# A change to a kernel

A Trainium2 kernel in raw Bass. Each change is traced through the code before it is run; then its result is given, and at the end why.

## The inputs

From the reference program:

~~~python
kernel_name = 'mk_xattn_ffn_d2_seqx_r8_34bc14'
~~~

The reference program's inputs, by name, type and shape:

~~~text
x: float32 [1, 1024, 128]
ctx_1024: float32 [1, 6404, 128]
mask_BxS2_ik0: int32 [1, 6404]
L0_xattn_Wq: float32 [128, 128]
L0_xattn_bq: float32 [128]
L0_xattn_Wk: float32 [128, 128]
L0_xattn_bk: float32 [128]
L0_xattn_Wv: float32 [128, 128]
L0_xattn_bv: float32 [128]
L0_ffn_norm_scale: float32 [128]
L0_ffn_wg: float32 [128, 16]
L0_ffn_bg: float32 [16]
L0_ffn_w1: float32 [16, 128, 256]
L0_ffn_b1: float32 [16, 256]
L0_ffn_w2: float32 [16, 128, 128]
L0_ffn_b2: float32 [16, 128]
L1_xattn_ln_l_w: float32 [128]
L1_xattn_ln_l_b: float32 [128]
L1_xattn_ln_c_w: float32 [128]
L1_xattn_ln_c_b: float32 [128]
L1_xattn_Wq: float32 [128, 1024]
L1_xattn_Wkv: float32 [128, 2048]
L1_xattn_Wo: float32 [1024, 128]
L1_xattn_bo: float32 [128]
L1_ffn_Wg: float32 [128, 8]
L1_ffn_We: float32 [8, 128, 128]
~~~

## The kernel

This version passes the check below. Parts that the changes do not touch are left out, as marked.

~~~python
import math
from contextlib import ExitStack
import concourse.bass as bass
from concourse import mybir
F32 = mybir.dt.float32
F16 = mybir.dt.float16
BF16 = mybir.dt.bfloat16
I32 = mybir.dt.int32
ALU = mybir.AluOpType
ACT = mybir.ActivationFunctionType
AX = mybir.AxisListType
P = 128
SQ = 1024
# ... lines 14 to 16 left out
KC = -(-SK // 512)
KT4 = 4 * KC
KPAD = KT4 * P
LAST = SK - (KT - 1) * P
D = 128
H = 16
W0 = 8
QUADS = H // 4
D1 = 64
VW = 2 * D1 + 1
VW0 = 2 * W0 + 1
# ... lines 28 to 39 left out
SA = 16.0
SW = 256.0
SCORE = SA * SA
# ... lines 43 to 48 left out
ENTRY_SPREAD = 0.98 * SPREAD / 2 * SCORE / W0
C_ID = 0
C_ROWSEL = C_ID + P
C_NLOW_K = C_ROWSEL + 4
C_NLOW_Q = C_NLOW_K + 1
C_ADD_K = C_NLOW_Q + 1
C_ADD_Q = C_ADD_K + 1
# ... lines 56 to 59 left out
C_N = C_VROW + 1
# ... lines 61 to 66 left out
def build(nc, x, ctx, ctx_t, mask, consts, mask_sel, w0, b0, bv0, norm_scale, wg0, bg0, ew0, b2,
          ln1, w1, wo, bo, wg1, we1, out):
    with ExitStack() as stack:
# ... lines 70 to 73 left out
        def sem(name):
            return stack.enter_context(nc.semaphore(name))
        cst = sb("cst", [P, C_N], F32)
        cn_hi = sb("cn_hi", [P, KPAD], F16)
        cn_lo = sb("cn_lo", [P, KPAD], F16)
        probs = sb("probs", [P, 2, SQ], F32)
        xres = sb("xres", [P, QT, D], F32)
        xhat = sb("xhat", [P, QT, D], F32)
        small = sb("small", [P, 1792], F32)
# ... lines 83 to 92 left out
        cT_hi = r.take(KPAD, F16)
        cT_lo = r.take(KPAD, F16)
        v0_at = r.at
        v0 = r.take(KT4 * H * (VW0 + 1), F16).rearrange("p (t h w) -> p t h w", h=H, w=VW0 + 1)
        w0_hi = r.take(2 * 512 + D, F16)
        w0_lo = r.take(2 * 512 + D, F16)
        xT_hi = r.take(SQ, F16)
        xT_lo = r.take(SQ, F16)
        msel = r.take(KC * P, F16)[0:KC, :]
        mask_rows = r.take(512, F16)[0:KC, :]
# ... lines 103 to 105 left out
        ks = r.take(QUADS * KPAD, F16).rearrange("p (g n) -> p g n", g=QUADS)
        assert r.at <= ARENA
        r = Region(arena, ks_at)
        c_raw = r.take(KT4 * D).rearrange("p (t d) -> p t d", d=D)
        cT = r.take(KPAD)
        r = Region(arena, qz_at)
        xb = r.take(2 * 512).rearrange("p (b n) -> p b n", b=2)
        yf = r.take(2 * 512).rearrange("p (b n) -> p b n", b=2)
# ... lines 114 to 118 left out
        probs0 = [probs[:, 0, :], probs[:, 1, :], r.take(SQ), r.take(SQ)]
        plow0 = [r.take(SQ, F16), r.take(SQ, F16)]
        w0f = probs[:, :, :].rearrange("p b n -> p (b n)")[:, 0:2 * 512 + D]
        kf = probs[:, :, :].rearrange("p b (c n) -> p (b c) n", n=512)
        qtmp = xhat[:, 0:4, :].rearrange("p t d -> p (t d)").bitcast(F16)
        mp = probs[:, :, :].rearrange("p b n -> p (b n)")[:, 0:KC * H * QT].rearrange(
# ... lines 125 to 133 left out
        xn = r.take(QT * D).rearrange("p (t d) -> p t d", d=D)
        gT = r.take(SQ)[0:E0, :]
        b2s = r.take(D)[0:E0, :]
        nscale = r.take(D)
        wg0s = r.take(E0)
        bg0s = r.take(E0)
        bos = r.take(D)
# ... lines 141 to 147 left out
        wos = r.take(8 * D).rearrange("p (c n) -> p c n", c=8)
        we1s = r.take(E1 * D)
        xT1 = r.take(SQ)
        bo1 = r.take(D)
# ... lines 152 to 158 left out
        probs1 = [probs[:, 0, :], probs[:, 1, :], r.take(SQ), r.take(SQ)]
# ... lines 160 to 175 left out
        b0s = r.take(2 * QUADS)
        qkcol = r.take(2 * QUADS)
# ... lines 178 to 196 left out
        bvs = r.take(D)
        ln1s = r.take(4)
        ln1c = r.take(4)
# ... lines 200 to 202 left out
        qbound = r.take(QUADS)
# ... lines 204 to 209 left out
        ident = cst[:, C_ID:C_ID + P]
        def rowsel(j):
            return cst[:, C_ROWSEL + j:C_ROWSEL + j + 1]
        S = psum("S", [P, 2, SQ], F32)
        A = psum("A", [P, 4, 512], F32)
        S4 = S[:, :, :].rearrange("p b (c n) -> p (b c) n", n=512)
        T4 = A[:, :, :]
        M4 = [S4[:, 0:2, :], S4[:, 2:4, :], T4[:, 0:2, :], T4[:, 2:4, :]]
# ... lines 218 to 220 left out
        ld_ctx_t = sem("ld_ctx_t")
# ... lines 222 to 230 left out
        dve_step = sem("dve_step")
        pool_step = sem("pool_step")
        w0_split = sem("w0_split")
        var_ready = sem("var_ready")
        std_ready = sem("std_ready")
        hat_ready = sem("hat_ready")
        hatT_ready = sem("hatT_ready")
        hatT_copied = sem("hatT_copied")
        latf_ready = sem("latf_ready")
        cT_hi_ready = sem("cT_hi_ready")
# ... lines 241 to 247 stand in the diff
        k0_hi = sem("k0_hi")
        k0_done = sem("k0_done")
        v0_psum = sem("v0_psum")
        v0_done = sem("v0_done")
        v0_hi = sem("v0_hi")
        v0_ones = sem("v0_ones")
        q0_psum = sem("q0_psum")
        q0_f = sem("q0_f")
        q0_done = sem("q0_done")
        bounds_ready = sem("bounds_ready")
# ... lines 258 to 260 left out
        mx_read = sem("mx_read")
# ... lines 262 to 308 left out
        PIECE = KPAD // 4
        block = stack.enter_context(nc.Block())
        @block.sync
        def _(sp):
            sp.dma_start(cst[:, :], consts).then_inc(ld_cst, 16)
# ... lines 314 to 325 left out
            with sp.Fori(0, E0 // EWBUF - 1) as i:
# ... lines 327 to 330 left out
            for dst, src in ((wos, wo), (we1s, we1), (bo1, bo), (wg1s, wg1)):
                sp.dma_start(dst, src).then_inc(ld_end, 16)
            sp.wait_ge(out_ready, 1)
            sp.dma_start(out.rearrange("(t p) d -> p t d", p=P), xres[:, :, :]).then_inc(stored, 16)
            sp.wait_ge(stored, 16)
        @block.gpsimd
        def _(pool):
            steps = [0]
            def step(ins):
                steps[0] += 1
# ... lines 341 to 346 stand in the diff
            step(nc.gpsimd.tensor_scalar(w1f, w1f, SW, None, ALU.mult))
            step(nc.gpsimd.tensor_copy(w1_hi, w1f))
            nc.gpsimd.tensor_tensor(w1_lo, w1f, w1_hi, ALU.subtract).then_inc(w1_split, 1)
            pool.sem_inc(proj_done, 3)
            def low(n, o, f, h):
                pool.wait_ge(proj_done, n + 3)
                pool.wait_ge(proj_read, n + 2)
                nc.gpsimd.tensor_tensor(o, f, h, ALU.subtract).then_inc(proj_done, 1)
            def slots1(h, b, c, u, first=None, last=False):
                n = h * PROJ + 3 * c + (2 if first is None else first)
                flat = proj_f.rearrange("p b n -> p (b n)")
                if u < 2:
                    k = k1[D1:P, b, bass.ds(512 * c + 256 * u, 256)]
                    low(n + u, k, proj_f[D1:P, u, :], k)
                elif u == 2 and not last:
                    v = v1[b][:, bass.ds(4 * c, 4), :]
                    low(n + 2, v[:, :, 0:D1], proj_f[:, 2, :].rearrange("p (t w) -> p t w", w=D1), v[:, :, D1:2 * D1])
                elif u == 2:
# ... lines 365 to 367 left out
                    nc.gpsimd.tensor_tensor(v[:, :, 0:D1], proj_f[:, 2, 0:2 * D1].rearrange("p (t w) -> p t w", w=D1),
                                            v[:, :, D1:2 * D1], ALU.subtract).then_inc(v1_last, 1)
                    pool.wait_ge(v1_last, h + 1)
                    v = v1[b][0:LAST, 4 * c + 2, :]
                    nc.gpsimd.tensor_tensor(v[:, 0:D1], proj_f[0:LAST, 2, 2 * D1:3 * D1], v[:, D1:2 * D1],
                                            ALU.subtract).then_inc(proj_done, 1)
                elif first is not None:
                    q = slice(first * 512, first * 512 + 512)
                    low(n + 3, q1_lo[:, b, q], flat[:, 0:512], q1_hi[:, b, q])
            def output1(h):
# ... lines 378 to 383 left out
                nc.gpsimd.tensor_tensor(acc_s, acc_f[:, :, 0:D1], acc_f[:, :, D1:2 * D1], ALU.add)\
# ... lines 385 to 387 left out
                nc.gpsimd.tensor_tensor(o1[:, :, bass.ds(D1 * h, D1)], acc_s,
                                        rec.unsqueeze(2).to_broadcast([P, QT, D1]), ALU.mult).then_inc(head_done, 1)
            def projections1(h, b, out_head=None):
# ... lines 391 to 395 left out
                with pool.Fori(2, KC - 1) as c:
# ... lines 397 to 405 left out
            with pool.Fori(1, H // 2 - 1) as pair:
# ... lines 407 to 415 left out
        def _(act):
            for dst, src, s in ((w0f, w0, ld_w0), (b0s, b0, ld_b0), (bvs, bv0, ld_b0),
                                (mask_i, mask, ld_mask), (msel_f, mask_sel, ld_mask), (cT, ctx_t, ld_ctx_t)):
                act.dma_start(dst, src).then_inc(s, 16)
            act_sqrt(act, 1, xstd, xvar)
            act.wait_ge(hatT_ready, 1)
            nc.scalar.activation(xT_hi, S[:, 0, :], ACT.Copy, scale=SA).then_inc(hatT_copied, 1)
            act.wait_ge(ld_ctx_t, 16)
            for i in range(4):
                nc.scalar.activation(cT_hi[:, i * PIECE:(i + 1) * PIECE], cT[:, i * PIECE:(i + 1) * PIECE],
                                     ACT.Copy, scale=SA).then_inc(cT_hi_ready, 1)
            act_sqrt(act, 2, cstd, cvar)
            act.sem_inc(yf_ready, 2)
# ... lines 429 to 463 stand in the diff
                    for u in range(4):
                        g = 4 * n + u
                        act.wait_ge(scores_ready[0], g + 1)
# ... lines 467 to 472 stand in the diff
            with act.Else():
                attention0(0, KC)
            act_sqrt(act, 3, xstd, xvar)
            act_sqrt(act, 4, xstd, xvar)
            act.wait_ge(hatT_ready, 2)
            nc.scalar.copy(fT, S[:, 0, :]).then_inc(hatT_copied, 1)
            act.wait_ge(gmax_done, 1)
            nc.scalar.activation(gate[:, :, :], lg[:, :, :], ACT.Exp).then_inc(gexp_done, 1)
            act.wait_ge(gateT_ready, 1)
            nc.scalar.copy(gT, S[0:E0, 0, :]).then_inc(gateT_copied, 1)
            nc.scalar.preload_act_table(ACT.Sigmoid)
            with act.Fori(0, E0 // EWBUF) as i:
                for b in range(EWBUF):
# ... lines 486 to 488 left out
                    nc.scalar.activation(fa[b % 2], S[:, 0, :], ACT.Identity, bias=ewb[:, b, 3 * P:3 * P + 1])\
                        .then_inc(a_raw, 1)
                    act.wait_ge(s_ready, e + 1)
                    nc.scalar.activation(fb[b % 2], S[:, 1, :], ACT.Identity, bias=ewb[:, b, 3 * P + 1:3 * P + 2])\
                        .then_inc(h_read, 1)
                    act.wait_ge(a_ready, e + 1)
                    nc.scalar.activation(fsig[b % 2], fa[b % 2], ACT.Sigmoid, scale=ALPHA).then_inc(sig_ready, 1)
# ... lines 496 to 498 left out
            nc.scalar.activation(probs[:, 0, :], S[:, 0, :], ACT.Identity, bias=ln1c[:, 1:2],
                                 scale=ln1c[:, 0:1]).then_inc(latf_ready, 1)
            nc.scalar.preload_act_table(ACT.Exp)
            def evacuate(n, out_hi, scale, width, at, bank, rows=P):
                act.wait_ge(proj_psum, n + 1)
                src = T4[0:rows, bank, 0:width]
                f = proj_f[0:rows, :, :].rearrange("p b n -> p (b n)")[:, at:at + width]
                nc.scalar.activation(out_hi, src if len(out_hi.shape) == 2 else src.rearrange(
                    "p (t w) -> p t w", w=D1), ACT.Copy, scale=scale).then_inc(proj_hi, 1)
                nc.scalar.activation(f, src, ACT.Copy, scale=scale).then_inc(proj_read, 1)
            def k1_slot(n, c, half, b, bank):
                act.wait_ge(proj_done, n + 3 - half)
                evacuate(n, k1[:, b, bass.ds(512 * c + 256 * half, 256)], 1.0 / SW, 256, 256 * half,
                         bank)
            def v1_slot(n, c, b, last, bank):
                act.wait_ge(proj_done, n + 1)
                if not last:
                    evacuate(n, v1[b][:, bass.ds(4 * c, 4), D1:2 * D1], 1.0 / SW, 4 * D1, 512, bank)
# ... lines 517 to 519 left out
                nc.scalar.activation(o[:, 4 * c:4 * c + 2, D1:2 * D1], T4[:, bank, 0:2 * D1].rearrange(
                    "p (t w) -> p t w", w=D1), ACT.Copy, scale=1.0 / SW)
                nc.scalar.activation(o[0:LAST, 4 * c + 2, D1:2 * D1], T4[0:LAST, bank, 2 * D1:3 * D1], ACT.Copy,
                                     scale=1.0 / SW).then_inc(proj_hi, 1)
                nc.scalar.activation(proj_f[:, 2, 0:3 * D1], T4[:, bank, 0:3 * D1], ACT.Copy,
                                     scale=1.0 / SW).then_inc(proj_read, 1)
            def q1_slot(n, half, b, bank):
                act.wait_ge(proj_done, n + 3)
                evacuate(n, q1_hi[:, b, half * 512:half * 512 + 512], 1.0 / SW, 512, 0, bank)
# ... lines 529 to 537 left out
            def exp1(g, u):
                act.wait_ge(scores_ready[1], g + 1)
                act.wait_ge(pv_done[1], g + 1)
                nc.scalar.activation(probs1[u % 4], S[:, u % 2, :], ACT.Exp, bias=shift1,
                                     scale=1.0 / (SCORE * math.sqrt(D1))).then_inc(exp_done[1], 1)
            def copy_sums(h):
                act.wait_ge(pv_done[1], (h + 1) * KT4 + 4)
                act.wait_ge(head_done, h + 1)
                for k in range(3):
                    q = slice(3 * k, min(3 * k + 3, QT))
                    w = (q.stop - q.start) * VW
                    last = nc.scalar.copy(acc_f[:, q, :], T4[:, k, 0:w].rearrange("p (q w) -> p q w", w=VW))
                last.then_inc(acc_copied, 1)
            def head1(h, hb, first_head=False, last_head=False):
                def chunk(c, first=None, last=False):
# ... lines 553 to 559 left out
                chunk(0, 0)
                chunk(1, 1)
                with act.Fori(2, KC - 1) as c:
                    chunk(c)
                chunk(KC - 1, last=True)
            act.sem_inc(exp_done[1], 2)
# ... lines 566 to 569 left out
            with act.Fori(2, KC - 1) as c:
# ... lines 571 to 578 left out
            with act.Fori(1, H // 2 - 1) as pair:
# ... lines 580 to 591 left out
            nc.scalar.activation(gate1[:, :, :], lg1[:, :, :], ACT.Exp).then_inc(gexp_done, 1)
        @block.tensor
        def _(pe):
# ... lines 595 to 605 left out
            pe.wait_ge(hatT_copied, 2)
            pe.sem_inc(tr_done, 2)
            def ctx_transposes(c, b):
                pe.wait_ge(xb_ready, c + 1)
                pe.wait_ge(yf_ready, c + 1)
                for u in range(4):
                    last = nc.tensor.transpose(S4[:, b, u * P:(u + 1) * P], xb[:, b, u * P:(u + 1) * P], ident)
                last.then_inc(tr_done, 1)
            with pe.Fori(0, KC // 2) as i:
                for b in range(2):
# ... lines 616 to 641 stand in the diff
                w = slice(g * P, (g + 1) * P)
                for half in range(2):
                    n = slice(half * 512, half * 512 + 512)
                    last = split_product(S[:, g % 2, n], w0_hi[:, w], w0_lo[:, w], xT_hi[:, n], xT_lo[:, n])
# ... lines 646 to 652 stand in the diff
            for j in range(4):
# ... lines 654 to 659 stand in the diff
                            pe.wait_ge(mx_read, (h * NC + c) * 4 + k + 1)
                            for m in range(2):
                                last = nc.tensor.matmul(M4[k][:, m, :], qz[:, h, (2 * k + m) * P:(2 * k + m + 1) * P],
                                                        ks[:, h // 4, bass.ds(512 * (C0 + c), 512)], start=True, stop=True)
                            last.then_inc(mx_psum, 1)
                for n in range(8):
                    pe.wait_ge(maxsel_ready, n + 1)
                    if n >= 4:
                        pe.wait_ge(maxT_read, n - 3)
                    for u in range(4):
                        last = nc.tensor.transpose(S4[:, n % 4, u * P:(u + 1) * P], maxsel[:, n % 2, u, :], ident)
                    last.then_inc(maxT_ready, 1)
                def scores0(g, u, quad, h, t):
                    pe.wait_ge(exp_done[0], g + 1)
                    for half in range(2):
                        last = nc.tensor.matmul(S[:, u % 2, half * 512:half * 512 + 512], ks[:, quad, bass.ds(P * t, P)],
                                                qz[:, h, half * 512:half * 512 + 512], start=True, stop=True)
                    last.then_inc(scores_ready[0], 1)
                def pv0(g, u, h, t, a):
                    pe.wait_ge(low_ready[0], g + 1)
                    for q in range(QT):
                        o = T4[:, a, q * VW0:(q + 1) * VW0]
                        nc.tensor.matmul(o, hi(probs0[u], q), v0[:, t, h, 0:VW0], start=False, stop=False,
                                         skip_group_check=True)
                        last = nc.tensor.matmul(o[:, W0:VW0], plow0[u % 2][:, q * P:(q + 1) * P], v0[:, t, h, W0:VW0],
                                                start=False, stop=False, skip_group_check=True)
# ... lines 686 to 692 stand in the diff
                def quad0(quad, last_quad):
                    for j in range(4):
                        h = quad * 4 + j
                        def chunk(c, last):
                            for u in range(4):
                                g = 4 * (h * NC + c) + u
                                t = 4 * (C0 + c) + u
                                if not last or u < 4 - AHEAD:
                                    scores0(g + AHEAD, u + AHEAD, quad, h, t + AHEAD)
                                elif j < 3 or not last_quad:
                                    scores0(g + AHEAD, u + AHEAD, quad + (j == 3), h + 1, 4 * C0 + u + AHEAD - 4)
# ... lines 704 to 706 left out
                        with pe.Fori(0, NC - 1) as c:
                            chunk(c, False)
                        chunk(NC - 1, True)
                with pe.Fori(0, QUADS - 1) as quad:
                    quad0(quad, False)
                quad0(QUADS - 1, True)
# ... lines 713 to 720 left out
            for t in range(QT):
                last = nc.tensor.matmul(T4[:, 2, t * E0:(t + 1) * E0], fT[:, t * P:(t + 1) * P], wg0s,
# ... lines 723 to 729 left out
            for t in range(QT):
                last = nc.tensor.matmul(T4[:, t // 4, (t % 4) * P:(t % 4 + 1) * P], gT[:, t * P:(t + 1) * P], b2s,
                                        start=True, stop=True)
            last.then_inc(b2_ready, 1)
            def expert_h(e, b, i):
                pe.wait_ge(ld_ew[b], 16 * i + 16)
                pe.wait_ge(h_read, e + 1)
                for ab in range(2):
                    for half in range(2):
                        n = slice(half * 512, half * 512 + 512)
# ... lines 740 to 742 left out
            def expert_y(e, b):
                pe.wait_ge(s_ready, e + 3)
                pe.wait_ge(y_added, e + 1)
                for t in range(QT):
                    last = nc.tensor.matmul(T4[:, t // 4, (t % 4) * P:(t % 4 + 1) * P], fs[:, t * P:(t + 1) * P],
# ... lines 748 to 750 left out
            with pe.Fori(0, E0 // EWBUF - 1) as i:
# ... lines 752 to 764 left out
            def free_bank(n, u, early):
# ... lines 766 to 771 left out
                return T4[:, 3 - u if early else 3, :]
            def k1_slot(h, n, c, half, early):
                bank = free_bank(n, half, early)
                k = bass.ds(512 * c + 256 * half, 256)
                split_product(bank[:, 0:256], wk1_hi[:, h, :], wk1_lo[:, h, :], cn_hi[:, k], cn_lo[:, k])\
                    .then_inc(proj_psum, 1)
            def v1_slot(h, n, c, last, early):
                bank = free_bank(n, 2, early)
                for u in range(3 if last else 4):
                    t = bass.ds(512 * c + P * u, P)
                    o = bank[:, u * D1:(u + 1) * D1]
                    nc.tensor.matmul(o, cn_hi[:, t], wv1_hi[:, h, :], start=(u == 0), stop=False, skip_group_check=True)
                    nc.tensor.matmul(o, cn_hi[:, t], wv1_lo[:, h, :], start=False, stop=False, skip_group_check=True)
                    end = nc.tensor.matmul(o, cn_lo[:, t], wv1_hi[:, h, :], start=False, stop=True,
                                           skip_group_check=True)
                end.then_inc(proj_psum, 1)
            def q1_slot(h, n, half, early):
                bank = free_bank(n, 3, early)
                k = slice(half * 512, half * 512 + 512)
# ... lines 791 to 800 left out
            def scores1(g, u, hb, t):
                pe.wait_ge(exp_done[1], g + 1)
                for half in range(2):
                    n = slice(half * 512, half * 512 + 512)
                    k = k1[:, hb, bass.ds(P * t, P)]
# ... lines 806 to 808 left out
            def pv1(g, u, hb, t, first):
                pe.wait_ge(low_ready[1], g + 1)
                for q in range(QT):
                    at = (q % 3) * VW
                    o = T4[:, q // 3, at:at + VW]
# ... lines 814 to 818 left out
            def head1(h, hb, first_head=False, last_head=False):
                def chunk(c, first=None, last=False):
# ... lines 821 to 834 left out
                chunk(0, 0)
                chunk(1, 1)
                with pe.Fori(2, KC - 1) as c:
                    chunk(c)
                chunk(KC - 1, last=True)
            pe.sem_inc(pv_done[1], 4)
# ... lines 841 to 843 left out
            with pe.Fori(2, KC - 1) as c:
# ... lines 845 to 853 left out
            with pe.Fori(1, H // 2 - 1) as pair:
# ... lines 855 to 867 left out
            for t in range(QT):
                for c in range(8):
                    last = nc.tensor.matmul(T4[:, t // 4, (t % 4) * P:(t % 4 + 1) * P], oT[:, c, t * P:(t + 1) * P],
# ... lines 871 to 874 left out
            for t in range(QT):
                last = nc.tensor.matmul(T4[:, 2, t * E1:(t + 1) * E1], xT1[:, t * P:(t + 1) * P], wg1s,
# ... lines 877 to 886 left out
        def _(dve):
            steps = [0]
            norms = [0]
            def step(ins):
                steps[0] += 1
                ins.then_inc(dve_step, 1)
                dve.wait_ge(dve_step, steps[0])
            def finish_stats(st, tmp, mean, var):
                step(nc.vector.tensor_tensor(mean, st[:, :, 1], st[:, :, 4], ALU.add))
                step(nc.vector.tensor_tensor(tmp, st[:, :, 1], st[:, :, 4], ALU.subtract))
                step(nc.vector.tensor_scalar(mean, mean, 0.5, None, ALU.mult))
                step(nc.vector.tensor_scalar(tmp, tmp, 0.5, None, ALU.mult))
                step(nc.vector.tensor_tensor(tmp, tmp, tmp, ALU.mult))
                step(nc.vector.tensor_tensor(var, st[:, :, 2], st[:, :, 5], ALU.add))
                step(nc.vector.tensor_scalar(var, var, 1.0 / D, EPS, ALU.mult, ALU.add))
                return nc.vector.tensor_tensor(var, var, tmp, ALU.add)
# ... lines 903 to 911 left out
            def layer_norm(src, dst, ready=None):
                row_stats(src)
                rsqrt_var(finish_stats(bst, stat[:, 0:QT], xmean, xvar), xstd, xrstd)
                for t in range(QT):
                    last = nc.vector.tensor_scalar(dst[:, t, :], src[:, t, :], xmean[:, t:t + 1], xrstd[:, t:t + 1],
                                                   ALU.subtract, ALU.mult)
# ... lines 918 to 925 left out
            step(nc.vector.tensor_scalar(w0f, w0f, SW, None, ALU.mult))
            step(nc.vector.tensor_copy(w0_hi, w0f))
            nc.vector.tensor_tensor(w0_lo, w0f, w0_hi, ALU.subtract).then_inc(w0_split, 1)
            dve.wait_ge(ld_mask, 32)
            nc.vector.tensor_scalar(mask_rows, mask_i, -MASKED, MASKED, ALU.mult, ALU.add)
            nc.vector.tensor_copy(msel, msel_f).then_inc(w0_split, 1)
            step(nc.vector.memset(bounds, -3.0e38))
            step(nc.vector.tensor_reduce(bounds[0:KC, 0:1], mask_rows, AX.X, ALU.max))
            dve.wait_ge(ld_b0, 32)
            dve.wait_ge(ld_cst, 16)
            nc.vector.tensor_reduce(bounds[:, 2:3], b0s[:, QUADS:2 * QUADS], AX.X, ALU.max, apply_absolute_value=True)
            for i, scale in ((0, SA / math.sqrt(W0)), (1, SA)):
                c = slice(i * QUADS, (i + 1) * QUADS)
                add = cst[:, C_ADD_Q if i == 0 else C_ADD_K:][:, 0:1]
                last = nc.vector.tensor_scalar(qkcol[:, c], b0s[:, c], scale, add, ALU.mult, ALU.add)
            step(nc.vector.tensor_scalar(ln1c, cst[:, C_LN:C_LN + 4], SA, None, ALU.mult))
            dve.wait_ge(hatT_copied, 1)
            nc.vector.scalar_tensor_tensor(out=xT_lo, in0=S[:, 0, :], scalar=SA, in1=xT_hi, op0=ALU.mult,
                                           op1=ALU.subtract).then_inc(hatT_copied, 1)
            dve.wait_ge(ld_ctx, 32)
            with dve.Fori(0, KC) as c:
                for u in range(4):
# ... lines 948 to 954 stand in the diff
                    t = 4 * c + u
# ... lines 956 to 1000 stand in the diff
                    dve.wait_ge(q0_done, g)
                step(nc.vector.tensor_copy(qtmp, probs[:, g % 2, :]))
                step(nc.vector.scalar_tensor_tensor(out=qtmp, in0=qtmp, scalar=cst[:, C_NLOW_Q:C_NLOW_Q + 1],
                                                    in1=probs[:, g % 2, :], op0=ALU.mult, op1=ALU.add))
                nc.vector.tensor_reduce(qbound[:, g:g + 1], qtmp, AX.X, ALU.max, apply_absolute_value=True)
# ... lines 1006 to 1014 stand in the diff
            dve.wait_ge(boundsT_ready, 1)
            for j, (start, end, op) in enumerate(((0, KC - WINDOW, ALU.max), (KC - WINDOW, KC, ALU.max),
                                                  (P, 2 * P, ALU.add), (2 * P, 3 * P, ALU.max),
                                                  (3 * P, 4 * P, ALU.max))):
                last = nc.vector.tensor_reduce(decide[0:1, j:j + 1], S4[0:1, 0, start:end], AX.X, op)
            step(last)
            before, inside, weighted, bias, query, key, x_ok, y_ok = (decide[0:1, j:j + 1] for j in range(8))
            step(nc.vector.tensor_tensor(key, weighted, bias, ALU.add))
            step(nc.vector.tensor_tensor(key, key, query, ALU.mult))
            step(nc.vector.tensor_scalar(key, key, ENTRY_SPREAD / SA, None, ALU.is_lt))
            step(nc.vector.tensor_scalar(x_ok, before, MASKED / 2, None, ALU.is_lt))
            step(nc.vector.tensor_scalar(y_ok, inside, MASKED / 2, None, ALU.is_gt))
# ... lines 1027 to 1032 stand in the diff
                            dve.wait_ge(mx_psum, (h * NC + c) * 4 + k + 1)
                            nc.vector.tensor_reduce(mp[:, c, h, 2 * k:2 * k + 2], M4[k], AX.X, ALU.max)\
                                .then_inc(mx_read, 1)
                dve.wait_ge(mx_read, 4 * NC * H + 4)
                step(nc.vector.tensor_reduce(mx, mp.rearrange("p c h q -> p (h q) c"), AX.X, ALU.max))
                step(nc.vector.memset(maxsel, 0.0))
                for n in range(8):
                    g, half = n // 2, n % 2
                    if n >= 2:
                        dve.wait_ge(maxT_ready, n - 1)
                    m = mx[:, 4 * g * QT:4 * (g + 1) * QT].rearrange("p (j q) -> p q j", j=4)[:, 4 * half:4 * half + 4, :]
                    nc.vector.tensor_scalar(maxsel[:, n % 2, :, MAX_ROW::32], m, -1.0 / SCORE, SHIFT0, ALU.mult, ALU.add)\
                        .then_inc(maxsel_ready, 1)
                    dve.wait_ge(maxT_ready, n + 1)
                    for j in range(4):
                        o = qz[:, 4 * g + j, half * 512:half * 512 + 512]
                        last = nc.vector.scalar_tensor_tensor(out=o, in0=S4[:, n % 4, :], scalar=rowsel(j), in1=o,
                                                              op0=ALU.mult, op1=ALU.add)
                    last.then_inc(maxT_read, 1)
                for a in range(2):
                    nc.vector.memset(T4[:, a, 0:QT * VW0], 0.0).then_inc(acc_zero, 1)
                def low0(g, u):
                    dve.wait_ge(exp_done[0], g + 3)
                    dve.wait_ge(pv_done[0], g + 3)
                    nc.vector.tensor_tensor(plow0[u % 2], probs0[u], probs0[u].bitcast(BF16)[:, 1::2], ALU.subtract)\
                        .then_inc(low_ready[0], 1)
                def lows0(h, c):
                    for u in range(4):
                        low0(4 * (h * NC + c) + u, u)
                def output0(h, a):
                    acc = T4[:, a, 0:QT * VW0].rearrange("p (q w) -> p q w", w=VW0)
                    o = h0[:, :, bass.ds(W0 * h, W0)]
                    dve.wait_ge(pv_done[0], (h + 1) * (4 * NC) + 4)
                    dve.wait_ge(acc_read, 5 * h + 1)
                    nc.vector.tensor_scalar(rec, acc[:, :, 2 * W0], SA, None, ALU.mult).then_inc(acc_read, 1)
                    nc.vector.tensor_copy(o, acc[:, :, 0:W0]).then_inc(acc_read, 1)
                    dve.wait_ge(acc_read, 5 * h + 3)
                    nc.vector.reciprocal(rec, rec).then_inc(acc_read, 1)
                    nc.vector.tensor_tensor(o, acc[:, :, W0:2 * W0], o, ALU.add).then_inc(acc_read, 1)
                    dve.wait_ge(acc_read, 5 * h + 5)
                    nc.vector.tensor_tensor(o, o, rec.unsqueeze(2).to_broadcast([P, QT, W0]), ALU.mult).then_inc(acc_read, 1)
                    nc.vector.memset(T4[:, a, 0:QT * VW0], 0.0).then_inc(acc_zero, 1)
                def head0(h, a, last_head=False):
                    with dve.Fori(1, NC) as c:
# ... lines 1077 to 1080 left out
                dve.sem_inc(acc_read, 1)
                lows0(0, 0)
                with dve.Fori(0, H // 2 - 1) as pair:
# ... lines 1084 to 1095 left out
            step(nc.vector.tensor_tensor(xres[:, :, :], xres[:, :, :], h0[:, :, :], ALU.add))
            nc.vector.tensor_tensor(xres[:, :, :], xres[:, :, :], bvs.unsqueeze(1).to_broadcast([P, QT, D]), ALU.add)\
# ... lines 1098 to 1102 left out
            step(nc.vector.tensor_tensor(xmean, xmean, xmean, ALU.mult))
            rsqrt_var(nc.vector.tensor_tensor(xvar, xvar, xmean, ALU.add), xstd, xrstd)
            dve.wait_ge(ld_ffn0, 64)
            for t in range(QT):
                last = nc.vector.scalar_tensor_tensor(out=xn[:, t, :], in0=xhat[:, t, :], scalar=xrstd[:, t:t + 1],
                                                      in1=nscale, op0=ALU.mult, op1=ALU.mult)
            last.then_inc(hat_ready, 1)
            step(nc.vector.tensor_tensor(xres[:, :, :], xres[:, :, :], xhat[:, :, :], ALU.add))
            def ranks(src, n, rk, buf, k):
                gt = buf[:, 0:QT * n * n].rearrange("p (t e f) -> p t e f", e=n, f=n)
                eq = buf[:, QT * n * n:2 * QT * n * n].rearrange("p (t e f) -> p t e f", e=n, f=n)
                tri = cst[:, C_TRI:C_TRI + E0 * E0].rearrange("p (e f) -> p e f", e=E0)[:, 0:n, 0:n]
# ... lines 1115 to 1120 left out
                for t in range(QT):
                    last = nc.vector.tensor_tensor(eq[:, t, :, :], eq[:, t, :, :], tri, ALU.mult)
                step(last)
                step(nc.vector.tensor_tensor(gt, gt, eq, ALU.add))
                step(nc.vector.tensor_reduce(rk, gt, AX.X, ALU.add))
                step(nc.vector.tensor_scalar(rk, rk, k - 0.5, None, ALU.is_lt))
            dve.wait_ge(logits_ready, 1)
            step(nc.vector.tensor_tensor(lg[:, :, :], T4[:, 2, 0:QT * E0].rearrange("p (t e) -> p t e", e=E0),
                                         bg0s.unsqueeze(1).to_broadcast([P, QT, E0]), ALU.add))
            ranks(lg, E0, rank, fab, TOP0)
            step(nc.vector.tensor_reduce(gmax, lg[:, :, :], AX.X, ALU.max))
            nc.vector.tensor_tensor(lg[:, :, :], lg[:, :, :], gmax.unsqueeze(2).to_broadcast([P, QT, E0]),
                                    ALU.subtract).then_inc(gmax_done, 1)
            dve.wait_ge(gexp_done, 1)
            step(nc.vector.tensor_tensor(gate[:, :, :], gate[:, :, :], rank[:, :, :], ALU.mult))
            step(nc.vector.tensor_reduce(gsum, gate[:, :, :], AX.X, ALU.add))
            step(nc.vector.reciprocal(grec, gsum))
            nc.vector.tensor_tensor(gate[:, :, :], gate[:, :, :], grec.unsqueeze(2).to_broadcast([P, QT, E0]),
                                    ALU.mult).then_inc(gates_ready, 1)
            y8 = T4[:, 0:2, :].rearrange("p b (t d) -> p (b t) d", d=D)
            dve.wait_ge(b2_ready, 1)
            step(nc.vector.tensor_tensor(xres[:, :, :], xres[:, :, :], y8, ALU.add))
            dve.sem_inc(h_read, 1)
            dve.sem_inc(y_added, 1)
            dve.sem_inc(s_ready, 2)
            dve.sem_inc(glu_done, 2)
# ... lines 1147 to 1151 left out
            def expert_s(e, b):
                dve.wait_ge(sig_ready, e + 1)
                nc.vector.tensor_tensor(fsig[b], fsig[b], fa[b], ALU.mult).then_inc(glu_done, 1)
                dve.wait_ge(glu_done, e + 3)
                dve.wait_ge(b_ready, e + 1)
                nc.vector.scalar_tensor_tensor(out=fs, in0=fb[b], scalar=1.0, in1=fsig[b], op0=ALU.add, op1=ALU.mult)\
                    .then_inc(s_ready, 1)
            def expert_add(e):
                dve.wait_ge(y_ready, e + 1)
                for t in range(QT):
                    last = nc.vector.scalar_tensor_tensor(out=xres[:, t, :], in0=y8[:, t, :],
                                                          scalar=gate[:, t, bass.ds(e, 1)], in1=xres[:, t, :],
                                                          op0=ALU.mult, op1=ALU.add)
# ... lines 1165 to 1170 left out
            with dve.Fori(1, E0 // 2) as i:
# ... lines 1172 to 1190 left out
            step(nc.vector.tensor_copy(lat_hi, probs[:, 0, :]))
            nc.vector.tensor_tensor(lat_lo, probs[:, 0, :], lat_hi, ALU.subtract).then_inc(hatT_copied, 2)
            dve.sem_inc(proj_read, 1)
            dve.sem_inc(head_done, 1)
# ... lines 1195 to 1198 left out
            def low1(g, u):
                dve.wait_ge(clipped, g + 1)
                dve.wait_ge(pv_done[1], g + 3)
                nc.vector.tensor_tensor(plow1[u % 2], probs1[u], probs1[u].bitcast(BF16)[:, 1::2], ALU.subtract)\
                    .then_inc(low_ready[1], 1)
            def head1(h, first_head=False, last_head=False):
                def chunk(c, last=False):
# ... lines 1206 to 1210 left out
                chunk(0)
                if not first_head:
                    reciprocals(h - 1)
                with dve.Fori(1, KC - 1) as c:
                    chunk(c)
                chunk(KC - 1, True)
            def reciprocals(h):
                dve.wait_ge(acc_copied, h + 1)
                nc.vector.tensor_scalar(rec, acc_f[:, :, 2 * D1], SA, None, ALU.mult).then_inc(acc_rec, 1)
# ... lines 1220 to 1223 left out
            with dve.Fori(1, H - 1) as h:
# ... lines 1225 to 1229 left out
            step(nc.vector.tensor_tensor(xres[:, :, :], xres[:, :, :], y8, ALU.add))
            step(nc.vector.tensor_tensor(xres[:, :, :], xres[:, :, :], bo1.unsqueeze(1).to_broadcast([P, QT, D]),
                                         ALU.add))
            layer_norm(xres, xhat, hat_ready)
            dve.wait_ge(logits_ready, 2)
            step(nc.vector.tensor_copy(lg1[:, :, :], T4[:, 2, 0:QT * E1].rearrange("p (t e) -> p t e", e=E1)))
            step(nc.vector.tensor_reduce(gmax, lg1[:, :, :], AX.X, ALU.max))
            nc.vector.tensor_tensor(lg1[:, :, :], lg1[:, :, :], gmax.unsqueeze(2).to_broadcast([P, QT, E1]),
                                    ALU.subtract).then_inc(gmax_done, 1)
            dve.wait_ge(gexp_done, 2)
            for passes in range(2):
                step(nc.vector.tensor_reduce(gsum, gate1[:, :, :], AX.X, ALU.add))
                if passes == 1:
                    step(nc.vector.tensor_scalar(gsum, gsum, 1e-9, None, ALU.add))
                step(nc.vector.reciprocal(grec, gsum))
                step(nc.vector.tensor_tensor(gate1[:, :, :], gate1[:, :, :],
                                             grec.unsqueeze(2).to_broadcast([P, QT, E1]), ALU.mult))
                if passes == 0:
                    ranks(gate1, E1, rank1, probs[:, 0, :], TOP1)
                    step(nc.vector.tensor_tensor(gate1[:, :, :], gate1[:, :, :], rank1[:, :, :], ALU.mult))
            for t in range(QT):
                dve.wait_ge(ex1_ready, t + 1)
                for e in range(E1):
                    last = nc.vector.scalar_tensor_tensor(
                        out=xres[:, t, :], in0=S[:, t % 2, e * P:(e + 1) * P], scalar=gate1[:, t, e:e + 1],
                        in1=xres[:, t, :], op0=ALU.mult, op1=ALU.add)
# ... lines 1256 to 1260 left out
def kernel(**inputs):
# ... lines 1262 to 1266 left out
    def rows0(w):
        t = np.zeros((D, H, 4, W0), f32)
        t[:, :, 0:3, :] = w.T.reshape(D, H, 1, W0)
        return t.reshape(D, H * 32)
    def col0(b):
        t = np.zeros((H, 4, W0), f32)
        t[:, 0:3, :] = b.reshape(H, 1, W0)
        return t.reshape(QUADS, P).T
    def twice(w):
        t = np.zeros((D, H, 2, D1), f32)
# ... lines 1277 to 1281 left out
    cst = np.zeros((P, C_N), f32)
# ... lines 1283 to 1335 left out
~~~

## The check

Each version is built for the chip and then run in the instruction-level simulator with its race detector on. The run must end, and the outputs must be finite and agree with the reference within bounds. A version can fail by a data race, a semaphore race, a deadlock, NaN or inf, wrong values, a read of memory that it has not written, or a refusal by the build. The simulator fills memory that was never written with NaN and refuses most reads of bytes that still belong to an earlier tile.

## Change 1, to the kernel above

~~~diff
--- before.py
+++ after.py
@@ -241,7 +241,6 @@
         xb_ready = sem("xb_ready")
         tr_done = sem("tr_done")
         yf_ready = sem("yf_ready")
-        cn_hi_ready = sem("cn_hi_ready")
         cn_done = sem("cn_done")
         k0_psum = sem("k0_psum")
         k0_f = sem("k0_f")
@@ -341,6 +340,16 @@
                 ins.then_inc(pool_step, 1)
                 pool.wait_ge(pool_step, steps[0])
             nc.gpsimd.memset(c_raw[:, KT - 1:KT4, :], 0.0).then_inc(raw_zeroed, 1)
+            pool.sem_inc(cn_done, 2)
+            def cn_low(c, b):
+                n = bass.ds(512 * c, 512)
+                pool.wait_ge(yf_ready, c + 3)
+                pool.wait_ge(cn_done, c + 2)
+                nc.gpsimd.tensor_tensor(cn_lo[:, n], yf[:, b, :], cn_hi[:, n], ALU.subtract).then_inc(cn_done, 1)
+            with pool.Fori(0, KC // 2) as i:
+                for b in range(2):
+                    cn_low(2 * i + b, b)
+            cn_low(KC - 1, 0)
             pool.wait_ge(w0_split, 2)
             nc.gpsimd.memset(v0[:, :, :, 2 * W0:VW0], 1.0).then_inc(v0_ones, 1)
             pool.wait_ge(ld_w1, 32)
@@ -429,35 +438,35 @@
             def scaled(c, b):
                 act.wait_ge(tr_done, c + 3)
                 act.wait_ge(cn_done, c + 1)
+                nc.scalar.activation(cn_hi[:, bass.ds(512 * c, 512)], S4[:, b, :], ACT.Identity, bias=ln1c[:, 3:4],
+                                     scale=ln1c[:, 2:3])
                 nc.scalar.activation(yf[:, b, :], S4[:, b, :], ACT.Identity, bias=ln1c[:, 3:4],
                                      scale=ln1c[:, 2:3]).then_inc(yf_ready, 1)
             with act.Fori(0, KC // 2) as i:
                 for b in range(2):
                     scaled(2 * i + b, b)
             scaled(KC - 1, 0)
-            act.sem_inc(k0_f, 4)
-            with act.Fori(0, KC) as c:
-                for g in range(QUADS):
-                    act.wait_ge(k0_psum, 4 * c + g + 1)
-                    act.wait_ge(k0_done, 4 * c + g + 1)
-                    nc.scalar.activation(kf[:, g, :], S4[:, g, :], ACT.Identity, bias=qkcol[:, QUADS + g:QUADS + g + 1],
-                                         scale=1.0 / SW).then_inc(k0_f, 1)
-                for u in range(4):
-                    act.wait_ge(v0_psum, 4 * c + u + 1)
-                    nc.scalar.activation(v0[:, 4 * c + u, :, W0:2 * W0],
-                                         T4[:, u, 0:D].rearrange("p (h w) -> p h w", w=W0),
-                                         ACT.Copy, scale=1.0 / SW).then_inc(v0_hi, 1)
             for g in range(QUADS):
                 act.wait_ge(q0_psum, g + 1)
                 if g >= 2:
                     act.wait_ge(q0_done, g - 1)
-                else:
-                    act.wait_ge(k0_done, 4 * KC + 4)
                 nc.scalar.activation(probs[:, g % 2, :], S[:, g % 2, :], ACT.Identity, bias=qkcol[:, g:g + 1],
                                      scale=SA / (SA * SW * math.sqrt(W0))).then_inc(q0_f, 1)
-            nc.scalar.preload_act_table(ACT.Exp)
+            act.sem_inc(k0_f, 4)
             act.sem_inc(exp_done[0], 2)
             def attention0(C0, NC):
+                with act.Fori(0, NC) as c:
+                    for g in range(QUADS):
+                        act.wait_ge(k0_psum, 4 * c + g + 1)
+                        act.wait_ge(k0_done, 4 * c + g + 1)
+                        nc.scalar.activation(kf[:, g, :], S4[:, g, :], ACT.Identity, bias=qkcol[:, QUADS + g:QUADS + g + 1],
+                                             scale=1.0 / SW).then_inc(k0_f, 1)
+                    for u in range(4):
+                        act.wait_ge(v0_psum, 4 * c + u + 1)
+                        nc.scalar.activation(v0[:, 4 * (C0 + c) + u, :, W0:2 * W0],
+                                             T4[:, u, 0:D].rearrange("p (h w) -> p h w", w=W0),
+                                             ACT.Copy, scale=1.0 / SW).then_inc(v0_hi, 1)
+                nc.scalar.preload_act_table(ACT.Exp)
                 act.wait_ge(mx_read, 4 * NC * H + 4)
                 act.wait_ge(maxT_read, 8)
                 with act.Fori(0, NC * H) as n:
@@ -467,6 +476,7 @@
                         act.wait_ge(pv_done[0], g + 1)
                         nc.scalar.activation(probs0[u], S[:, u % 2, :], ACT.Exp, scale=1.0 / SCORE)\
                             .then_inc(exp_done[0], 1)
+            act.wait_ge(q0_done, QUADS)
             act.wait_ge(window_ready, 1)
             with act.If(act.value_load(window[0:1, :], min_val=0, max_val=1) > 0):
                 attention0(KC - WINDOW, WINDOW)
@@ -616,26 +626,7 @@
                     ctx_transposes(2 * i + b, b)
             ctx_transposes(KC - 1, 0)
             pe.wait_ge(w0_split, 2)
-            pe.wait_ge(cT_hi_ready, 5)
             pe.wait_ge(yf_ready, KC + 2)
-            with pe.Fori(0, KC) as c:
-                for g in range(QUADS):
-                    pe.wait_ge(k0_f, 4 * c + g + 1)
-                    chunk = bass.ds(512 * c, 512)
-                    w = slice(512 + g * P, 512 + (g + 1) * P)
-                    nc.tensor.matmul(S4[:, g, :], w0_hi[:, w], cT_hi[:, chunk], start=True, stop=False)
-                    nc.tensor.matmul(S4[:, g, :], w0_lo[:, w], cT_hi[:, chunk], start=False, stop=False)
-                    nc.tensor.matmul(S4[:, g, :], w0_hi[:, w], cT_lo[:, chunk], start=False, stop=False)
-                    nc.tensor.matmul(S4[:, g, :], msel[:, bass.ds(P * c, P)], mask_rows, start=False,
-                                     stop=True).then_inc(k0_psum, 1)
-                for u in range(4):
-                    pe.wait_ge(v0_done, 4 * c + u + 1)
-                    tile = bass.ds(512 * c + u * P, P)
-                    nc.tensor.matmul(T4[:, u, 0:D], cT_hi[:, tile], w0_hi[:, 1024:1024 + D], start=True, stop=False)
-                    nc.tensor.matmul(T4[:, u, 0:D], cT_hi[:, tile], w0_lo[:, 1024:1024 + D], start=False, stop=False)
-                    nc.tensor.matmul(T4[:, u, 0:D], cT_lo[:, tile], w0_hi[:, 1024:1024 + D], start=False,
-                                     stop=True).then_inc(v0_psum, 1)
-            pe.wait_ge(k0_f, 4 * KC + 4)
             for g in range(QUADS):
                 if g >= 2:
                     pe.wait_ge(q0_f, g - 1)
@@ -646,7 +637,6 @@
                 last.then_inc(q0_psum, 1)
             pe.wait_ge(q0_f, QUADS)
             pe.wait_ge(q0_done, QUADS)
-            pe.wait_ge(k0_done, 4 * KC + 4)
             def hi(p, q):
                 return p[:, q * P:(q + 1) * P].bitcast(BF16)[:, 1::2]
             pe.wait_ge(bounds_ready, 1)
@@ -654,6 +644,25 @@
                 last = nc.tensor.transpose(S4[0:1, 0, j * P:(j + 1) * P], bounds[:, j:j + 1], ident)
             last.then_inc(boundsT_ready, 1)
             def attention0(C0, NC):
+                pe.wait_ge(cT_hi_ready, 5)
+                with pe.Fori(0, NC) as c:
+                    for g in range(QUADS):
+                        pe.wait_ge(k0_f, 4 * c + g + 1)
+                        chunk = bass.ds(512 * (C0 + c), 512)
+                        w = slice(512 + g * P, 512 + (g + 1) * P)
+                        nc.tensor.matmul(S4[:, g, :], w0_hi[:, w], cT_hi[:, chunk], start=True, stop=False)
+                        nc.tensor.matmul(S4[:, g, :], w0_lo[:, w], cT_hi[:, chunk], start=False, stop=False)
+                        nc.tensor.matmul(S4[:, g, :], w0_hi[:, w], cT_lo[:, chunk], start=False, stop=False)
+                        nc.tensor.matmul(S4[:, g, :], msel[:, bass.ds(P * (C0 + c), P)], mask_rows, start=False,
+                                         stop=True).then_inc(k0_psum, 1)
+                    for u in range(4):
+                        pe.wait_ge(v0_done, 4 * c + u + 1)
+                        tile = bass.ds(512 * (C0 + c) + u * P, P)
+                        nc.tensor.matmul(T4[:, u, 0:D], cT_hi[:, tile], w0_hi[:, 1024:1024 + D], start=True, stop=False)
+                        nc.tensor.matmul(T4[:, u, 0:D], cT_hi[:, tile], w0_lo[:, 1024:1024 + D], start=False, stop=False)
+                        nc.tensor.matmul(T4[:, u, 0:D], cT_lo[:, tile], w0_hi[:, 1024:1024 + D], start=False,
+                                         stop=True).then_inc(v0_psum, 1)
+                pe.wait_ge(k0_done, 4 * NC + 4)
                 with pe.Fori(0, H) as h:
                     with pe.Fori(0, NC) as c:
                         for k in range(4):
@@ -686,7 +695,7 @@
                     last.then_inc(pv_done[0], 1)
                 pe.sem_inc(pv_done[0], 4)
                 pe.wait_ge(maxT_read, 8)
-                pe.wait_ge(v0_done, 4 * KC + 4)
+                pe.wait_ge(v0_done, 4 * NC + 4)
                 pe.wait_ge(v0_ones, 1)
                 for u in range(AHEAD):
                     scores0(u, u, 0, 0, 4 * C0 + u)
@@ -948,7 +957,6 @@
                     last = nc.vector.bn_stats(cbn[:, 4 * c + u, :], c_raw[:, 4 * c + u, :])
             step(nc.vector.memset(rec, 0.0))
             rsqrt_var(finish_stats(cbn, stat, cmean, cvar), cstd, crstd)
-            dve.sem_inc(cn_done, 2)
             def normalized(c, b):
                 dve.wait_ge(tr_done, c + 1)
                 for u in range(4):
@@ -956,45 +964,16 @@
                     last = nc.vector.tensor_scalar(xb[:, b, u * P:(u + 1) * P], c_raw[:, t, :], cmean[:, bass.ds(t, 1)],
                                                    crstd[:, bass.ds(t, 1)], ALU.subtract, ALU.mult)
                 last.then_inc(xb_ready, 1)
-            def split(c, b):
-                n = bass.ds(512 * c, 512)
-                dve.wait_ge(yf_ready, c + 3)
-                nc.vector.tensor_copy(cn_hi[:, n], yf[:, b, :]).then_inc(cn_hi_ready, 1)
-                dve.wait_ge(cn_hi_ready, c + 1)
-                nc.vector.tensor_tensor(cn_lo[:, n], yf[:, b, :], cn_hi[:, n], ALU.subtract).then_inc(cn_done, 1)
             normalized(0, 0)
             with dve.Fori(0, KC // 2) as i:
                 normalized(2 * i + 1, 1)
-                split(2 * i, 0)
                 normalized(2 * i + 2, 0)
-                split(2 * i + 1, 1)
-            split(KC - 1, 0)
-            for i in range(4):
-                n = slice(i * PIECE, (i + 1) * PIECE)
-                dve.wait_ge(cT_hi_ready, i + 1)
-                last = nc.vector.scalar_tensor_tensor(out=cT_lo[:, n], in0=cT[:, n], scalar=SA, in1=cT_hi[:, n],
-                                                      op0=ALU.mult, op1=ALU.subtract)
-            last.then_inc(cT_hi_ready, 1)
+            dve.wait_ge(ld_ctx_t, 16)
             step(nc.vector.tensor_reduce(cmax, cT, AX.X, ALU.max, apply_absolute_value=True))
             step(nc.vector.tensor_tensor(bounds[:, 1:2], wmax, cmax, ALU.mult))
-            dve.wait_ge(cT_hi_ready, 5)
             dve.sem_inc(k0_done, 4)
             dve.sem_inc(v0_done, 4)
-            with dve.Fori(0, KC) as c:
-                n = bass.ds(512 * c, 512)
-                for g in range(QUADS):
-                    dve.wait_ge(k0_f, 4 * c + g + 5)
-                    nc.vector.tensor_copy(ks[:, g, n], kf[:, g, :]).then_inc(k0_hi, 1)
-                for g in range(QUADS):
-                    dve.wait_ge(k0_hi, 4 * c + g + 1)
-                    nc.vector.scalar_tensor_tensor(out=ks[:, g, n], in0=ks[:, g, n], scalar=cst[:, C_NLOW_K:C_NLOW_K + 1],
-                                                   in1=kf[:, g, :], op0=ALU.mult, op1=ALU.add).then_inc(k0_done, 1)
-                for u in range(4):
-                    v = v0[:, 4 * c + u, :, :]
-                    dve.wait_ge(v0_hi, 4 * c + u + 1)
-                    nc.vector.scalar_tensor_tensor(out=v[:, :, 0:W0], in0=T4[:, u, 0:D].rearrange("p (h w) -> p h w", w=W0),
-                                                   scalar=1.0 / SW, in1=v[:, :, W0:2 * W0], op0=ALU.mult,
-                                                   op1=ALU.subtract).then_inc(v0_done, 1)
+            dve.wait_ge(cn_done, KC + 2)
             for g in range(QUADS):
                 dve.wait_ge(q0_f, g + 1)
                 if g:
@@ -1006,9 +985,6 @@
                 for j in range(4):
                     last = nc.vector.tensor_scalar(qz[:, 4 * g + j, :], qtmp, rowsel(j), None, ALU.mult)
                 last.then_inc(q0_done, 1)
-            dve.wait_ge(q0_done, QUADS)
-            step(nc.vector.memset(probs[:, :, :], -3.0e38))
-            dve.sem_inc(mx_read, 4)
             step(nc.vector.tensor_reduce(decide[:, 0:1], qbound, AX.X, ALU.max))
             nc.vector.tensor_scalar(bounds[:, 3:4], decide[:, 0:1], cst[:, C_VROW:C_VROW + 1], None, ALU.mult)\
                 .then_inc(bounds_ready, 1)
@@ -1027,6 +1003,29 @@
             step(nc.vector.tensor_tensor(x_ok, x_ok, y_ok, ALU.mult))
             nc.vector.tensor_tensor(window[0:1, :], key, x_ok, ALU.mult).then_inc(window_ready, 1)
             def attention0(C0, NC):
+                dve.wait_ge(cT_hi_ready, 4)
+                n = slice(512 * C0, 512 * (C0 + NC))
+                nc.vector.scalar_tensor_tensor(out=cT_lo[:, n], in0=cT[:, n], scalar=SA, in1=cT_hi[:, n],
+                                               op0=ALU.mult, op1=ALU.subtract).then_inc(cT_hi_ready, 1)
+                dve.wait_ge(cT_hi_ready, 5)
+                with dve.Fori(0, NC) as c:
+                    n = bass.ds(512 * (C0 + c), 512)
+                    for g in range(QUADS):
+                        dve.wait_ge(k0_f, 4 * c + g + 5)
+                        nc.vector.tensor_copy(ks[:, g, n], kf[:, g, :]).then_inc(k0_hi, 1)
+                    for g in range(QUADS):
+                        dve.wait_ge(k0_hi, 4 * c + g + 1)
+                        nc.vector.scalar_tensor_tensor(out=ks[:, g, n], in0=ks[:, g, n], scalar=cst[:, C_NLOW_K:C_NLOW_K + 1],
+                                                       in1=kf[:, g, :], op0=ALU.mult, op1=ALU.add).then_inc(k0_done, 1)
+                    for u in range(4):
+                        v = v0[:, 4 * (C0 + c) + u, :, :]
+                        dve.wait_ge(v0_hi, 4 * c + u + 1)
+                        nc.vector.scalar_tensor_tensor(out=v[:, :, 0:W0], in0=T4[:, u, 0:D].rearrange("p (h w) -> p h w", w=W0),
+                                                       scalar=1.0 / SW, in1=v[:, :, W0:2 * W0], op0=ALU.mult,
+                                                       op1=ALU.subtract).then_inc(v0_done, 1)
+                dve.wait_ge(k0_done, 4 * NC + 4)
+                step(nc.vector.memset(probs[:, :, :], -3.0e38))
+                dve.sem_inc(mx_read, 4)
                 with dve.Fori(0, H) as h:
                     with dve.Fori(0, NC) as c:
                         for k in range(4):
~~~

### Trace

1. The hunks in order:
   - Semaphore `cn_hi_ready` is removed.
   - Pool gains `sem_inc(cn_done, 2)` and `cn_low`, which reads `yf` and `cn_hi` and writes `cn_lo`.
   - ACT: `scaled` also writes `cn_hi`. The K/V evacuations (`kf`, `v0`, banks S4 and T4) and the Exp preload move into `attention0`. The q0 loop loses its `k0_done` wait, and a wait on `q0_done` QUADS is added before the branch.
   - PE: the K/V projections move into `attention0`, indexed by C0 + c, and the `v0_done` and `k0_done` totals use NC.
   - DVE: `split`, the `cT_lo` pieces and the K/V low parts leave the common path. The waits on `ld_ctx_t` and `cn_done` KC + 2 are new.
   - DVE, after the q0 loop: three lines go, namely the wait on `q0_done`, the stepped memset of `probs` and `sem_inc(mx_read, 4)`. The memset and the increment return inside `attention0`, and the `cT_lo` work moves there too.

2. Context split. ACT reads S4[:, b] twice, first into `cn_hi`, then into `yf` with `yf_ready`.
   - Credit is 2, so chunk 0 takes `yf_ready` to 3. Pool waits `c + 3` = 3 and then `cn_done` ≥ 2, which is its own credit.
   - Chunk 1 waits 4 and 3. Chunk KC-1 waits KC+2 and KC+1.
   - ACT chunk 2 reuses `yf[:, 0]` after `cn_done` ≥ 3, which means chunk 0's low part is done.
   - Is `cn_hi` complete when Pool reads it? It is the earlier of two activations on ACT, whose queue the Trainium skill (TensorE page) calls strict FIFO, and the increment rides on the later one. The passing `copy_sums` signals three copies in this way. Closed by the `yf_ready` increment.
   - The operands are SBUF only, so they are legal for Pool.

3. Does the cn pipeline stall? DVE `normalized(c)` waits `tr_done` ≥ c+1 (credit 2), PE waits `xb_ready` and `yf_ready`, ACT waits `tr_done` c+3, and Pool comes last. Nothing upstream needs a later event from Pool except the `cn_done` two chunks back. No cycle.

4. q0 now runs before K.
   - PE writes S[:, 0] after `pe.wait_ge(yf_ready, KC + 2)`, so ACT has read the transposes.
   - ACT writes `probs[:, 0]` with no `k0_done` wait. The earlier user of those bytes is `w0f`, and PE's `w0_split` ≥ 2 precedes `q0_psum`, which closes it.
   - `qz` overlays `xb` and `yf`. DVE's `dve.wait_ge(cn_done, KC + 2)` comes before the first `qz` write, after Pool's last read of `yf` and, through ACT and PE, after the last read of `xb`.

5. K and V inside `attention0`.
   - `kf` covers all of `probs`. ACT waits `q0_done` QUADS before the branch, after DVE's stepped reads of `probs`.
   - `k0_f` has credit 4. PE trip c=0 needs 1..4, c=1 needs 5..8, and DVE waits 5..8 for c=0. These agree.
   - `k0_done` and `v0_done` also start at 4 and end at 4·NC+4, which matches the waits.
   - PE overwrites S4[:, 0], which holds the bounds transpose. `window_ready` follows the stepped reads of that row. PE's own wait before its branch is in lines left out.

6. `cT` and `ks` share bytes: c_raw and cT are KPAD·4 bytes each, and ks is 4·KPAD·2 bytes.
   - `cmax` reads `cT` after `ld_ctx_t`.
   - The window slice of `cT_lo` is made after ACT's four pieces (`cT_hi_ready` 4), and DVE waits for 5 before the first `ks` write.
   - The unfilled part of `cT_lo` is never read, since PE indexes `512 * (C0 + c)`.
   - Whether SP loads lean on an event that moved is in lines left out.

7. `mp` and `probs`. After `k0_done` ≥ 4·NC+4, the memset of -3.0e38 is stepped and `mx_read` gets its 4. Each `mp` write follows. Chunks outside the window keep -3.0e38, so the maximum over c is sound.

8. Now the neighbours of the removed lines after the q0 loop. The DVE sequence for g = 3 is:
   - `step(copy qtmp)` and `step(stt qtmp)`;
   - `nc.vector.tensor_reduce(qbound[:, g:g + 1], qtmp, ...)`, with no increment;
   - four `tensor_scalar` writes to `qz`, the last with `.then_inc(q0_done, 1)`, making `q0_done` 4;
   - directly next, `step(nc.vector.tensor_reduce(decide[:, 0:1], qbound, AX.X, ALU.max))`.

   Who writes `qbound[:, 3:4]`, and what orders that write before this read? Columns 0 to 2 are covered: at g = 3 the line `dve.wait_ge(q0_done, g)` waits for 3, which lies behind those reduces. Column 3 is covered only by `q0_done` reaching 4.

9. Does any wait for 4 remain on DVE before the read? Before the change `dve.wait_ge(q0_done, QUADS)` stood there, followed by a stepped memset, and either one sufficed. Both are gone from this place. The `step` around the `decide` reduce waits after that instruction, not before it. ACT and PE wait on `q0_done` QUADS, but that holds their queues, not DVE's.

10. Could the same queue be enough? The Trainium skill's VectorE page states that the DRAIN does not make a same-engine read-after-write safe, and that a semaphore is treated as needed. It also measures that one intervening DVE op removes the stale value on silicon. Four `tensor_scalar` ops intervene here, so the value would probably be right.

    A race detector, however, looks for an ordering edge, and there is none. The kernel is written to that rule: `finish_stats` steps every dependent op. After the unsignalled `bn_stats` stands `step(nc.vector.memset(rec, 0.0))`, whose wait covers them before `cbn` is read. The unsignalled `mask_rows` write is likewise followed by a stepped memset before its reduce. The suspicion stands: `qbound[:, 3:4]` is read with its write unordered.

11. Other removed waits. `bounds[:, 3:4]` reads `decide` after its step. In the branch, the memset of `probs` on DVE follows the wait on `k0_done`, so it does not race with `kf`. Step counts in the two branches are symmetric; how the counter is reset between them is in lines left out.

12. Weighing. The relocations of the projections, the credits, and the overlaid buffers close on printed lines. The one open place is DVE's read of `qbound` straight after the q0 loop, which lost both orderings when the `q0_done` wait and the stepped memset were moved out. It lies on the common path before the branch, so every run meets it. The values would likely agree, so the forecast is a report from the race detector on that SBUF column.

Verdict before the run: it fails with a data race (chance of passing: 12 in 100).

### Result

The version failed with a data race.

~~~text
RaceCondition: Single-core race (core 0)
READ(small) without proper synchronization with prior op WRITE(small) which is DVE instruction #178, but this READ is only synchronized with DVE instructions through #177.
Prior Instruction I-13291 : DVE TensorReduce wait:S[dve_step]>=34 out=[dt.float32@small_set+1232:[[1792, 128], [1, 1]]] in=[dt.float16@xhat_set:[[2048, 128], [1, 1024]]] op=AluOpType.max axis=AxisListType.X apply_absolute_value=True 
Current Instruction I-13296 : DVE TensorReduce out=[dt.float32@small_set+1239:[[1792, 128], [1, 1]]] in=[dt.float32@small_set+1229:[[1792, 128], [1, 4]]] op=AluOpType.max axis=AxisListType.X  update:S[dve_step]++1
~~~

## Trying a fix

Steps 8 to 10 found this fault. Instruction #178, I-13291, is the g = 3 reduce into `qbound[:, 3:4]`; I-13296 reads the four columns at `small_set+1229` for `decide`, synchronized only through #177. The dropped `q0_done` wait must return there.

~~~diff
--- before.py
+++ after.py
@@ -986,4 +986,5 @@
                     last = nc.vector.tensor_scalar(qz[:, 4 * g + j, :], qtmp, rowsel(j), None, ALU.mult)
                 last.then_inc(q0_done, 1)
+            dve.wait_ge(q0_done, QUADS)
             step(nc.vector.tensor_reduce(decide[:, 0:1], qbound, AX.X, ALU.max))
             nc.vector.tensor_scalar(bounds[:, 3:4], decide[:, 0:1], cst[:, C_VROW:C_VROW + 1], None, ALU.mult)\
~~~

The fourth `q0_done` increment rides on a later DVE instruction than the `qbound[:, 3:4]` reduce, so waiting for QUADS orders all four columns before `decide` reads them. The count is exactly 4 and needs nothing beyond earlier DVE work and its inputs, so no deadlock is added. The remaining risk is a second fault behind the first, in the moved projections, the overlaid buffers or the left-out lines; the printed counts close, which favours a pass. Chance of passing: 82 in 100.

The patched version passed the check.

The run confirms that the restored wait is enough for the check and that the check found no second fault behind the first; the patched version was not run on a chip. The patch cures the fault. Wrapping the `qbound` reduce in `step` would also order the write before the read, so the wait is not the only mend; that version was not run. The moved hunks passed together; none was tested alone.

## Why change 1 failed

The deciding rule is the checker's, shown by the message: a same-engine read-after-write on DVE needs an explicit drain or a wait that covers the write. A wait for an increment on a later compute instruction of DVE's strict FIFO queue can supply it.

In the passing kernel both `dve.wait_ge(q0_done, QUADS)` and the stepped memset of `probs` protected the read.

On a chip, not run: the VectorE page says the DRAIN does not make this read safe, but that one intervening DVE op removed the stale read in its measurement. Four intervene here, so likely only the checker objects.

The trace in hindsight. Steps 8 and 9 decided it, and they hold. Recounted, the g = 3 wait is for 3, four `tensor_scalar` ops intervene, and the credits in steps 2 and 5 agree. Step 10's weighing of the chip follows the VectorE page and was not run. Steps 5, 6 and 11 each left a point to lines left out: PE's wait before its branch, SP's loads, and the step counter across the branches. Step 12 therefore went too far when it said that the relocations and the overlaid buffers close on printed lines and that only one place was open. The patched version keeps all three and passed, so the check is settled on them, though the chip is not.

To carry over. When code between a loop and its consumer is moved elsewhere, check whether a removed wait or stepped instruction was what ordered the loop's last unsignalled write, since waits inside the loop may cover only the earlier trips.
